# Two graph-network blocks with edge aggregation, global mixing and routed expert feed-forward

A Trainium2 kernel in raw Bass, and a series of changes to it. Each change is traced through the code, then its result is given.

Each engine has its own instruction stream inside one block, and counted semaphores order the streams. Gpsimd sorts the 50000 edges by scattering records into `records_d`, then gathers source rows into the eight-slot ring `g`; the vector engine builds row matrices in `oh`, the tensor engine multiplies the two into four PSUM banks, and the vector engine adds the results into `acc`. The first block's expert layer scatters normalized tokens into `xs_d`, runs 56 tiles of 128 tokens through sync loads, tensor-engine matmuls, scalar-engine copies and stores and vector-engine evacuation, and gathers the results from `ys_d`. Tiles alternate between two PSUM banks per stage and, for loads and outputs, four SBUF slots, and several semaphores receive initial credits so that the first waits of a loop pass. Three more aggregation passes and a second expert layer follow before sync writes `vals` to the output.

## The inputs

The reference program's inputs, by name, type and shape:

~~~text
x: float32 [3125, 256]
src: int32 [50000]
dst: int32 [50000]
edge_weight: float32 [50000]
L0_gnn_weight: float32 [256, 256]
L0_mix_W_qk: float32 [2, 256, 256]
L0_mix_b_qk: float32 [2, 256]
L0_mix_W_v: float32 [256, 256]
L0_mix_b_v: float32 [256]
L0_mix_gamma: float32 [256]
L0_mix_beta: float32 [256]
L0_ffn_router_w: float32 [32, 256]
L0_ffn_router_b: float32 [32]
L0_ffn_W1: float32 [32, 256, 64]
L0_ffn_b1: float32 [32, 64]
L0_ffn_W2: float32 [32, 64, 256]
L0_ffn_b2: float32 [32, 256]
L1_gnn_W_in: float32 [256, 256]
L1_gnn_b_in: float32 [256]
L1_gnn_W_agg: float32 [3, 256, 256]
L1_gnn_W_self: float32 [3, 256, 256]
L1_gnn_b_hid: float32 [3, 256]
L1_gnn_W_out: float32 [256, 256]
L1_gnn_b_out: float32 [256]
L1_mix_W_qkv: float32 [256, 768]
L1_mix_b_qkv: float32 [768]
L1_mix_W_out: float32 [256, 256]
L1_mix_b_out: float32 [256]
L1_ffn_Wr: float32 [256, 8]
L1_ffn_br: float32 [8]
L1_ffn_W1: float32 [8, 256, 512]
L1_ffn_b1: float32 [8, 512]
L1_ffn_W2: float32 [8, 512, 256]
L1_ffn_b2: float32 [8, 256]
L1_ffn_gamma: float32 [256]
L1_ffn_beta: float32 [256]
~~~

## The kernel

This version passes the check below. Parts that the changes do not touch are left out, as marked.

~~~python
from contextlib import ExitStack
import concourse.bass as bass
from concourse import mybir
F32 = mybir.dt.float32
BF16 = mybir.dt.bfloat16
I32 = mybir.dt.int32
U32 = mybir.dt.uint32
ALU = mybir.AluOpType
ACT = mybir.ActivationFunctionType
AX = mybir.AxisListType.X
P = 128
N, D, E = 3125, 256, 50000
KD = D // P
T = -(-N // P)
TAIL = N - (T - 1) * P
NP = T * P
EC = -(-E // P)
EREST = E - (EC - 1) * P
U = 16
NT = -(-((E + T * (P - 1)) // P) // U) * U
RING = 8
SLOTS = 4
AW = D + 1
EX, H0 = 32, 64
FT = -(-((N + EX * (P - 1)) // P) // 4) * 4
EX1, H1 = 8, 512
J1 = 2 * H1 // P
EPS = 1e-5
CAPACITY = float(-(-N * 5 // (4 * EX1)))
CH = [(c * 512, min(512, N - c * 512)) for c in range(-(-N // 512))]
CHP = [(c * 512, min(512, NP - c * 512)) for c in range(-(-NP // 512))]
TG = [(0, 7), (7, 7), (14, 6), (20, 5)]
def gps_kernel(nc, x, src, dst, edge_weight, gnn0_W, mix0_Wqk, mix0_bqk, mix0_Wv, mix0_bv, mix0_gamma,
# ... lines 34 to 36 left out
    records_d = nc.dram_tensor("records_d", [P, NT, 3], F32).ap()
    rows_d = nc.dram_tensor("rows_d", [NP, D], F32).ap()
    xs_d = nc.dram_tensor("xs_d", [FT * P, D], F32).ap()
    ys_d = nc.dram_tensor("ys_d", [FT * P, D], F32).ap()
    with ExitStack() as ctx:
        def sb(name, shape, dt=F32):
            return ctx.enter_context(nc.sbuf_tensor(name, shape, dt))
        sems = {}
        def sem(name):
            if name not in sems:
                sems[name] = ctx.enter_context(nc.semaphore(name))
            return sems[name]
        x_sb = sb("x_sb", [P, T, D])
        rows = sb("rows", [P, T, D])
        xT = sb("xT", [P, KD, NP])
        hT = sb("hT", [P, KD, NP])
        vals = sb("vals", [P, T, D])
        accF = sb("accF", [P, (T + 1) * AW])
        acc = accF[:, :].rearrange("p (t w) -> p t w", w=AW)
        recs = sb("recs", [P, NT, 3])
        wA = sb("wA", [P, 4096])
        wB = sb("wB", [P, 2048])
        gF = sb("gF", [P, RING * AW])
        g = gF[:, :].rearrange("p (s w) -> p s w", w=AW)
        oh = sb("oh", [P, RING, P])
        xt = sb("xt", [P, 2, KD, P])
        idx = sb("idx", [P, U], I32)
        srt = sb("srt", [P, U, 3])
        misc = sb("misc", [P, 1280])
        rowb = misc[0:1, :]
        bins = misc[32:33, 0:NT].bitcast(I32)
        iotaT = misc[32:33, NT:2 * NT]
        ident = sb("ident", [P, P])
        tri = sb("tri", [P, P])
        ones = sb("ones", [P, P])
        iota = sb("iota", [P, P])
        rowok = sb("rowok", [P, 1])
        rowid = sb("rowid", [P, 1])
        small = sb("small", [P, 768])
        stats = sb("stats", [P, T, 6])
        mv = sb("mv", [P, T, 2])
        ln = sb("ln", [P, 4, T])
        bcast = sb("bcast", [P, D])
        banks = [ctx.enter_context(nc.psum_tensor(f"bank{i}", [P, 512], F32)) for i in range(8)]
        def cols(a, n):
            return small[:, a:a + n]
# ... lines 83 to 94 left out
        block = ctx.enter_context(nc.Block())
        ohs = accF[:, 0:T * EC // 2 + 1].bitcast(BF16)[:, 0:T * EC].rearrange("p (b j) -> p b j", j=EC)
        o = T * EC // 2 + 2
        srcI, dstI, wE, tmpI = (accF[:, o + EC * i:o + EC * (i + 1)] for i in range(4))
        srcI, dstI, tmpI = srcI.bitcast(I32), dstI.bitcast(I32), tmpI.bitcast(I32)
        EP = EC + 1
# ... lines 101 to 133 left out
        def pt(ap):
            return ap.rearrange("(t p) d -> p t d", p=P)
        def kp(ap):
            return ap.rearrange("(k p) n -> p k n", p=P)
        def row(ap):
            return ap.rearrange("(a n) -> a n", a=1)
        def tw(t):
            return P if t < T - 1 else TAIL
        @block.sync
        def _(sp):
            ld = sem("edges_loaded")
            sp.wait_ge(sem("edge_pad_set"), 3)
            for tile, a in ((srcI, src), (dstI, dst), (wE, edge_weight)):
                sp.dma_start(tile[:, 0:EC - 1], a[0:(EC - 1) * P].rearrange("(p j) -> p j", p=P)).then_inc(ld, 16)
                sp.dma_start(tile[0:EREST, EC - 1:EC],
                             a[(EC - 1) * P:E].rearrange("(p j) -> p j", j=1)).then_inc(ld, 16)
            sp.wait_ge(sem("x_pad_set"), 1)
            sp.dma_start(x_sb[:, 0:T - 1, :], pt(x[0:(T - 1) * P, :])).then_inc(sem("x_loaded"), 16)
# ... lines 152 to 155 left out
            sp.dma_start(Wk, kp(mix0_Wqk[1])).then_inc(w, 16)
            sp.dma_start(Wq, kp(mix0_Wqk[0])).then_inc(w, 16)
            sp.dma_start(colb[:, 0:2], mix0_bqk[1].rearrange("(k p) -> p k", p=P), allow_slow_non_contiguous=True).then_inc(w, 16)
            sp.dma_start(colb[:, 2:4], mix0_bqk[0].rearrange("(k p) -> p k", p=P), allow_slow_non_contiguous=True).then_inc(w, 16)
            sp.dma_start(colb[:, 4:6], mix0_gamma.rearrange("(k p) -> p k", p=P), allow_slow_non_contiguous=True).then_inc(w, 16)
            sp.dma_start(colb[:, 6:8], mix0_beta.rearrange("(k p) -> p k", p=P), allow_slow_non_contiguous=True).then_inc(w, 16)
            sp.dma_start(bcast[:, :], row(mix0_bv).to_broadcast([P, D])).then_inc(w, 16)
            sp.dma_start(rw, ffn0_rw).then_inc(w, 16)
            sp.dma_start(rowb[0:1, 0:EX], row(ffn0_rb)).then_inc(w, 16)
            sp.wait_ge(sem("recs_empty"), 1)
            sp.dma_start(records_d, recs[:, :, :]).then_inc(sem("records_emptied"), 16)
            for a, n in TG:
                sp.wait_ge(sem("rows_ready"), a + n)
                sp.dma_start(pt(rows_d)[:, a:a + n, :], rows[:, a:a + n, :]).then_inc(sem("rows_stored"), 16)
            sp.wait_ge(sem("sort_half0"), 16 * (8 * (EC // U) + EC % U))
            sp.wait_ge(sem("sort_half1"), 16 * 8 * (EC // U))
            sp.dma_start(recs[:, :, :], records_d).then_inc(sem("recs_loaded"), 16)
            sp.wait_ge(sem("acc_zero"), 1)
            xs_flat = xs_d.rearrange("(p a) d -> p (a d)", p=P)
            q = FT * D // 4
            for i in range(4):
                sp.dma_start(xs_flat[:, i * q:(i + 1) * q], accF[:, 0:q]).then_inc(sem("xs_zeroed"), 16)
            sp.wait_ge(sem("tokens_scattered"), 16 * T)
            sp.wait_ge(sem("expert_table"), 1)
            with sp.Fori(0, FT // 4) as it:
                for s in range(4):
                    sp.wait_ge(sem("f_y_done"), it * 4 + (s + 1))
                    e = sp.value_load(eidx[32:33, bass.ds(it * 4 + s, 1)], min_val=0, max_val=EX - 1)
                    f = sem(f"f_loaded{s}")
                    sp.dma_start(f_x[:, s, :], xs_d[bass.ds((it * 4 + s) * P, P), :]).then_inc(f, 16)
                    sp.dma_start(f_w1[:, s], ffn0_W1[bass.ds(e, 1)].rearrange("a (k p) n -> p (a k) n", p=P)).then_inc(f, 16)
                    sp.dma_start(f_w2[:, s, :], ffn0_W2[bass.ds(e, 1)].rearrange("a p n -> (a p) n")).then_inc(f, 16)
                    sp.dma_start(f_b1[:, s:s + 1], ffn0_b1[bass.ds(e, 1)].rearrange("a (p j) -> (a p) j", j=1)).then_inc(f, 16)
                    sp.dma_start(f_b2[:, s, :], ffn0_b2[bass.ds(e, 1)]).then_inc(f, 16)
            w = sem("w_block1")
            sp.wait_ge(sem("f_y_done"), 4 + FT)
            sp.dma_start(Wio[:, 0], kp(gnn1_Win)).then_inc(w, 16)
            sp.dma_start(Wio[:, 1], kp(gnn1_Wout)).then_inc(w, 16)
# ... lines 194 to 203 left out
            for l in range(3):
                if l > 0:
                    sp.wait_ge(sem("self_ready"), l)
                    sp.wait_ge(sem("agg_gathered"), l + 1)
                else:
                    sp.wait_ge(sem("v_bias_used"), 1)
                sp.dma_start(bcast[:, :], row(gnn1_bhid[l]).to_broadcast([P, D])).then_inc(sem("bhid_loaded"), 16)
# ... lines 211 to 220 left out
            for k in range(2):
                e = sp.value_load(eidx[0:1, k:k + 1], min_val=0, max_val=EX1 - 1)
                sp.dma_start(W1c[:, k], ffn1_W1[bass.ds(e, 1)].rearrange("a (k p) n -> p (a k) n", p=P)).then_inc(w, 16)
                sp.dma_start(W2c[:, k * J1 // 2:(k + 1) * J1 // 2, :],
                             ffn1_W2[bass.ds(e, 1)].rearrange("a (j p) n -> p (a j) n", p=P)).then_inc(w, 16)
                sp.dma_start(colb[:, k * J1 // 2:(k + 1) * J1 // 2],
                             ffn1_b1[bass.ds(e, 1)].rearrange("a (j p) -> p (a j)", p=P),
                             allow_slow_non_contiguous=True).then_inc(w, 16)
                sp.dma_start(rowb[0:1, k * D:(k + 1) * D], ffn1_b2[bass.ds(e, 1)]).then_inc(w, 16)
            for t in range(T):
                sp.wait_ge(sem("out_ready"), t + 1)
                sp.dma_start(out[t * P:t * P + tw(t), :], vals[0:tw(t), t, :]).then_inc(sem("out_stored"), 16)
            sp.wait_ge(sem("out_stored"), 16 * T)
            sp.wait_ge(sem("rows_stored"), 16 * 4 * len(TG))
            sp.wait_ge(sem("xs_zeroed"), 64)
        @block.gpsimd
        def _(pool):
            c = sem("consts")
            nc.gpsimd.iota(iota[:, :], pattern=[[1, P]], base=0, channel_multiplier=0,
                           allow_small_or_imprecise_dtypes=True).then_inc(c, 1)
            pool.wait_ge(c, 1)
            nc.gpsimd.iota(iotaT, pattern=[[1, NT]], base=0, channel_multiplier=0,
                           allow_small_or_imprecise_dtypes=True).then_inc(c, 1)
            pool.wait_ge(c, 2)
            nc.gpsimd.iota(rowid[:, :], pattern=[[0, 1]], base=0, channel_multiplier=1,
                           allow_small_or_imprecise_dtypes=True).then_inc(c, 1)
            nc.gpsimd.memset(ones[:, :], 1.0).then_inc(c, 1)
# ... lines 248 to 253 left out
            nc.gpsimd.tensor_scalar(rowok[:, :], rowid[:, :], float(TAIL), None, ALU.is_lt).then_inc(c, 1)
            copied = sem("sort_copied")
            def fill(h, j):
                nc.gpsimd.tensor_copy(idx[:, 8 * h:8 * h + 8], addr[:, bass.ds(j, 8)]).then_inc(copied, 1)
                nc.gpsimd.tensor_copy(srt[:, 8 * h:8 * h + 8, :], edge[:, bass.ds(j, 8), :]).then_inc(copied, 1)
            def scatter(u, rows_n, half):
                pool.indirect_dma_start(records_d.rearrange("p t c -> (p t) c"),
                                        bass.IndirectOffsetOnAxis(ap=idx[0:rows_n, u:u + 1], axis=0),
                                        srt[0:rows_n, u, :], None).then_inc(sem(f"sort_half{half}"), 16)
            pool.wait_ge(sem("records_emptied"), 16)
            pool.wait_ge(sem("edge_slots"), 1)
            fill(0, 0)
            with pool.Fori(0, EC // U) as it:
                pool.wait_ge(copied, it * 4 + 2)
                for u in range(8):
                    pool.sem_inc(sem("sort_turn"))
                    scatter(u, P, 0)
                pool.wait_ge(sem("sort_half1"), it * 128)
                fill(1, it * U + 8)
                pool.wait_ge(copied, it * 4 + 4)
                for u in range(8, 16):
                    pool.sem_inc(sem("sort_turn"))
                    scatter(u, P, 1)
                pool.wait_ge(sem("sort_half0"), it * 128 + 128)
                fill(0, it * U + 16)
            pool.wait_ge(copied, 4 * (EC // U) + 2)
            for u in range(EC % U):
                scatter(u, P if u < EC % U - 1 else EREST, 0)
            pool.wait_ge(sem("sort_half0"), 16 * (8 * (EC // U) + EC % U))
            nc.gpsimd.memset(gF[:, :], 1.0).then_inc(sem("g_ones"), 1)
            def gathers(a):
                pool.wait_ge(sem("rows_stored"), 16 * len(TG) * (a + 1))
                with pool.Fori(0, NT // U) as it:
                    for h in range(2):
                        n = it * U + (a * NT + 8 * h)
                        pool.wait_ge(sem("product"), n + 8)
                        nc.gpsimd.tensor_copy(idx[:, 8 * h:8 * h + 8], recs[:, bass.ds(it * U + 8 * h, 8), 0])\
                            .then_inc(sem("gather_idx"), 1)
                        pool.wait_ge(sem("gather_idx"), it * 2 + (a * NT // 8 + h + 1))
                        for u in range(8 * h, 8 * h + 8):
                            pool.wait_ge(sem("product"), it * U + (a * NT + u + 1 + U - RING))
                            pool.sem_inc(sem("gather_turn"))
                            pool.indirect_dma_start(g[:, u % RING, 0:D], None, rows_d,
                                                    bass.IndirectOffsetOnAxis(ap=idx[:, u:u + 1], axis=0))\
                                .then_inc(sem(f"gathered{u % RING}"), 16)
                pool.wait_ge(sem("product"), U + (a + 1) * NT)
                pool.sem_inc(sem("agg_gathered"))
            pool.wait_ge(sem("recs_loaded"), 16)
            pool.wait_ge(sem("g_ones"), 1)
            gathers(0)
            pool.wait_ge(sem("xs_zeroed"), 64)
            pool.wait_ge(sem("pos_ready"), 1)
            for t in range(T):
                pool.indirect_dma_start(xs_d, bass.IndirectOffsetOnAxis(ap=posI[0:tw(t), t:t + 1], axis=0),
                                        rows[0:tw(t), t, :], None).then_inc(sem("tokens_scattered"), 16)
            for s in range(4):
                pool.wait_ge(sem(f"f_stored{s}"), 16 * FT // 4)
            for t in range(T):
                pool.indirect_dma_start(vals[0:tw(t), t, :], None, ys_d,
                                        bass.IndirectOffsetOnAxis(ap=posI[0:tw(t), t:t + 1], axis=0))\
                    .then_inc(sem("tokens_back"), 16)
            pool.wait_ge(sem("pos_ready"), 1)
            nc.gpsimd.memset(gF[:, :], 1.0).then_inc(sem("g_ones"), 1)
            pool.wait_ge(sem("g_ones"), 2)
            for a in range(1, 4):
                gathers(a)
        @block.scalar
        def _(act):
            step = [0]
            def link(ins):
                step[0] += 1
                ins.then_inc(sem("act_step"), 1)
                act.wait_ge(sem("act_step"), step[0])
            def sqrt_of(k):
                act.wait_ge(sem("var_ready"), k + 1)
                nc.scalar.sqrt(ln[:, 1, :], ln[:, 0, :]).then_inc(sem("sqrt_ready"), 1)
            def take_transposed(s, dest):
                for t in range(T):
                    act.wait_ge(sem("tr_done"), s * T + t + 1)
                    nc.scalar.copy(dest[:, :, t * P:(t + 1) * P],
                                   banks[t % 2][:, 0:2 * P].rearrange("p (k n) -> p k n", k=KD))\
                        .then_inc(sem("tr_taken"), 1)
            def take_linearT(first, chunks, dest, bias):
                for e in range(KD):
                    for c, (a, n) in enumerate(chunks):
                        i = e * len(chunks) + c
                        act.wait_ge(sem("lt_done"), first + i + 1)
                        nc.scalar.activation(dest[:, e, a:a + n], banks[2 + i % 2][:, 0:n], ACT.Identity,
                                             bias=bias[:, e:e + 1]).then_inc(sem("lt_taken"), 1)
# ... lines 343 to 359 left out
                nc.scalar.copy(WqT[:, k, :], banks[k][:, 0:D]).then_inc(sem("wqT_taken"), 1)
            act.wait_ge(sem("mx_done"), KD + 1)
            for k in range(KD):
                nc.scalar.copy(Mx[:, k, :], banks[2 + k][:, 0:D]).then_inc(sem("mx_taken"), 1)
            nc.scalar.copy(rowb[0:1, 256:512], banks[6][0:1, 0:D]).then_inc(sem("mx_taken"), 1)
            act.wait_ge(sem("rwT_done"), 1)
            nc.scalar.copy(rwT, banks[0][:, 0:2 * EX].rearrange("p (k n) -> p k n", k=KD)).then_inc(sem("rwT_taken"), 1)
            sqrt_of(1)
            take_transposed(1, xT)
            with act.Fori(0, FT // 4) as it:
                for s in range(4):
                    act.wait_ge(sem("f_xt_done"), it * 4 + (s + 1))
                    act.wait_ge(sem("f_h_done"), it * 4 + (s + 1))
                    nc.scalar.copy(f_xT[:, s % 2], banks[s % 2][:, 0:2 * P].rearrange("p (k n) -> p k n", k=KD))\
                        .then_inc(sem("f_xt_taken"), 1)
                    act.wait_ge(sem("f_h_done"), it * 4 + (s + 3))
                    act.wait_ge(sem("f_o_done"), it * 4 + (s + 1))
                    nc.scalar.activation(f_h[:, s % 2, :], banks[2 + s % 2][0:H0, 0:P], ACT.Relu,
                                         bias=f_b1[:, s:s + 1]).then_inc(sem("f_h_taken"), 1)
                    act.wait_ge(sem("f_y_ready"), it * 4 + (s + 1))
                    act.dma_start(ys_d[bass.ds((it * 4 + s) * P, P), :], f_y[:, s, :]).then_inc(sem(f"f_stored{s}"), 16)
            sqrt_of(2)
            take_transposed(2, xT)
            take_linearT(KD * len(CH), CHP, hT, colb[:, 8:10])
            for t in range(T):
# ... lines 385 to 388 left out
                if t >= 1:
                    act.wait_ge(sem("kv_done"), t)
                link(nc.scalar.activation(oh[:, 0:2, :].rearrange("p a b -> p (a b)"), banks[2][:, D:2 * D], ACT.Square,
                                          bias=negm[:, 2 * t + 1:2 * t + 2]))
                nc.scalar.copy(oh[:, 2:4, :].rearrange("p a b -> p (a b)"), banks[3][:, 0:D]).then_inc(sem("v_ready"), 1)
                link(nc.scalar.mul(oh[:, 0:2, :].rearrange("p a b -> p (a b)"),
                                   oh[:, 0:2, :].rearrange("p a b -> p (a b)"), qk[:, 2 * t + 1:2 * t + 2]))
                nc.scalar.square(oh[:, 4:6, :].rearrange("p a b -> p (a b)"),
                                 oh[:, 0:2, :].rearrange("p a b -> p (a b)")).then_inc(sem("k2_ready"), 1)
                act.wait_ge(sem("q2_ready"), t + 1)
                nc.scalar.activation(oh[:, 6:8, :].rearrange("p a b -> p (a b)"), rows[:, t, :], ACT.Square,
                                     accum_out=q4[:, t:t + 1]).then_inc(sem("q4_ready"), 1)
                act.wait_ge(sem("vT_done"), t + 1)
# ... lines 402 to 443 left out
        def _(dve):
            step = [0]
            V = nc.vector
            def link(ins):
                step[0] += 1
                ins.then_inc(sem("dve_step"), 1)
                dve.wait_ge(sem("dve_step"), step[0])
            def layer_norm(k, source, dest, ready):
# ... lines 452 to 464 left out
            def newton(r, v, tmp):
                link(V.tensor_tensor(tmp, r, r, ALU.mult))
                link(V.tensor_tensor(tmp, tmp, v, ALU.mult))
                link(V.tensor_scalar(tmp, tmp, -0.5, 1.5, ALU.mult, ALU.add))
                link(V.tensor_tensor(r, r, tmp, ALU.mult))
            V.memset(srcI[:, EC - 1:EC], T * P).then_inc(sem("edge_pad_set"), 1)
            V.memset(dstI[:, EC - 1:EC], 0).then_inc(sem("edge_pad_set"), 1)
            V.memset(wE[:, EC - 1:EC], 0.0).then_inc(sem("edge_pad_set"), 1)
            V.memset(x_sb[:, T - 1, :], 0.0).then_inc(sem("x_pad_set"), 1)
            link(V.memset(recs[:, :, :], 0.0))
            V.memset(recs[:, :, 1], -1.0).then_inc(sem("recs_empty"), 1)
            V.memset(oneF, 1.0)
            V.memset(addr[:, EC:EP], 0.0)
# ... lines 478 to 489 left out
            def slots_of(nb, pre, total, k):
                dve.wait_ge(sem("bin_counts"), k + 1)
                link(V.tensor_scalar(cntI[:, 0:nb], total, float(P - 1), None, ALU.add))
                link(V.tensor_scalar(cntI[:, 0:nb], cntI[:, 0:nb], 7, None, ALU.logical_shift_right))
                link(V.tensor_copy(cnt[:, 0:nb], cntI[:, 0:nb]))
                link(V.tensor_tensor_scan(endt[:, 0:nb], ones[:, 0:nb], cnt[:, 0:nb], 0.0, ALU.mult, ALU.add))
                link(V.tensor_tensor(off[:, 0:nb], endt[:, 0:nb], cnt[:, 0:nb], ALU.subtract))
                link(V.tensor_scalar(off[:, 0:nb], off[:, 0:nb], float(P), -1.0, ALU.mult, ALU.add))
                link(V.tensor_tensor(off[:, 0:nb], off[:, 0:nb], pre, ALU.add))
# ... lines 499 to 506 left out
            link(V.tensor_scalar(tmpI, tmpI, 7, None, ALU.logical_shift_right))
            V.scalar_tensor_tensor(posF, srcI, float(NT), tmpI, ALU.mult, ALU.add).then_inc(sem("edge_slots"), 1)
            dve.wait_ge(sem("edge_slots"), 1)
            dve.wait_ge(sem("consts"), 8)
            q = NT // 4
            cmp = accF[32:33, 0:q * T].rearrange("p (t b) -> p t b", b=T)
            for i in range(4):
                link(V.tensor_tensor(cmp, iotaT[:, i * q:(i + 1) * q].unsqueeze(2).to_broadcast([1, q, T]),
                                     endt[32:33, 0:T].unsqueeze(1).to_broadcast([1, q, T]), ALU.is_ge))
                link(V.tensor_reduce(accF[32:33, q * T:q * T + q], cmp, AX, ALU.add))
                link(V.tensor_copy(bins[:, i * q:(i + 1) * q], accF[32:33, q * T:q * T + q]))
            dve.wait_ge(sem("x_loaded"), 32)
            layer_norm(0, x_sb, rows, "normed")
            V.memset(accF[:, :], 0.0).then_inc(sem("acc_zero"), 1)
            dve.wait_ge(sem("w_block0"), 11 * 16)
            for t in range(T):
# ... lines 523 to 526 left out
            dve.wait_ge(sem("lin_taken"), T)
            dve.sem_inc(sem("v_bias_used"))
            dve.wait_ge(sem("lt_taken"), KD * len(CH))
            for k in range(KD):
# ... lines 531 to 547 left out
                link(V.tensor_scalar(bn[:, k, :], bn[:, k, :], bnmv[:, 2 * k:2 * k + 1], bnt[:, 4 + k:5 + k],
                                     ALU.subtract, ALU.mult))
                V.tensor_scalar(bn[:, k, :], bn[:, k, :], colb[:, 4 + k:5 + k], colb[:, 6 + k:7 + k],
                                ALU.mult, ALU.add).then_inc(sem("bn_ready"), 1)
            for t in range(T):
                dve.wait_ge(sem("lin_done"), T + t + 1)
                V.tensor_tensor(x_sb[:, t, :], x_sb[:, t, :], banks[4 + t % 2][:, 0:D], ALU.add)\
                    .then_inc(sem("lin_taken"), 1)
            def aggregate(a):
                with dve.Fori(0, NT // U) as it:
                    for h in range(2):
                        for u in range(8 * h, 8 * h + 8):
                            dve.wait_ge(sem("product"), it * U + (a * NT + u + 1 + U - RING))
                            at = recs[:, bass.ds(it * U + u, 1), 1]
                            if a == 0:
                                ins = V.tensor_scalar(oh[:, u % RING, :], iota[:, :], at,
                                                      recs[:, bass.ds(it * U + u, 1), 2], ALU.is_equal, ALU.mult)
                            else:
                                ins = V.tensor_scalar(oh[:, u % RING, :], iota[:, :], at, None, ALU.is_equal)
                            ins.then_inc(sem("row_matrix"), 1)
                        for u in range(8 * h, 8 * h + 8):
                            tile = dve.value_load(bins[:, bass.ds(it * U + u, 1)], min_val=0, max_val=T)
                            dve.wait_ge(sem("product"), it * U + (a * NT + u + 1 + U))
                            dve.wait_ge(sem("summed"), it * U + (a * NT + u + SLOTS))
                            to = acc[:, bass.ds(tile, 1), :].rearrange("p a b -> p (a b)")
                            V.tensor_tensor(to, to, banks[4 + u % SLOTS][:, 0:AW], ALU.add).then_inc(sem("summed"), 1)
                dve.wait_ge(sem("summed"), (a + 1) * NT + SLOTS)
            dve.wait_ge(sem("recs_loaded"), 16)
            dve.wait_ge(sem("xs_zeroed"), 64)
            aggregate(0)
            link(V.tensor_tensor(x_sb[:, :, :], x_sb[:, :, :], acc[:, 0:T, 0:D], ALU.add))
            dve.wait_ge(sem("rows_stored"), 16 * len(TG))
            layer_norm(1, x_sb, rows, "normed")
            for t in range(T):
                dve.wait_ge(sem("lin_done"), 2 * T + t + 1)
                V.tensor_copy(r_lg[:, t, :], banks[4 + t % 2][:, 0:EX]).then_inc(sem("lin_taken"), 1)
            dve.wait_ge(sem("lin_taken"), 3 * T)
            for t in range(T):
                link(V.max(out=r_m8[:, t, :], in_=r_lg[:, t, :]))
                link(V.max_index(out=r_i8[:, t, :], in_max=r_m8[:, t, :], in_values=r_lg[:, t, :]))
            link(V.tensor_copy(r_eid, r_i8[:, :, 0]))
            link(V.tensor_tensor(r_oh, iota[:, 0:EX].unsqueeze(2).to_broadcast([P, EX, T]),
                                 r_eid.unsqueeze(1).to_broadcast([P, EX, T]), ALU.is_equal))
            link(V.tensor_scalar(r_oh[:, :, T - 1], r_oh[:, :, T - 1], rowok[:, :], None, ALU.mult))
            V.tensor_reduce(rowtot[:, 0:EX], r_oh, AX, ALU.add).then_inc(sem("edge_rowtot"), 1)
# ... lines 593 to 602 left out
            for i in range(4):
                n = FT // 4
                ce = wB[32:33, 0:n * EX].rearrange("p (t b) -> p t b", b=EX)
                link(V.tensor_tensor(ce, iotaT[:, i * n:(i + 1) * n].unsqueeze(2).to_broadcast([1, n, EX]),
                                     endt[32:33, 0:EX].unsqueeze(1).to_broadcast([1, n, EX]), ALU.is_ge))
                link(V.tensor_reduce(top[32:33, i * n:(i + 1) * n], ce, AX, ALU.add))
            V.tensor_scalar(eidx[32:33, 0:FT], top[32:33, 0:FT], float(EX - 1), None, ALU.min).then_inc(sem("expert_table"), 1)
            dve.sem_inc(sem("f_y_done"), 4)
            with dve.Fori(0, FT // 4) as it:
                for s in range(4):
                    dve.wait_ge(sem("f_o_done"), it * 4 + (s + 3))
                    for_store = sem(f"f_stored{s}")
                    dve.wait_ge(for_store, it * 16)
                    V.tensor_scalar(f_y[:, s, :], banks[4 + s % 2][:, 0:D], 0.0, None, ALU.max)\
                        .then_inc(sem("f_y_ready"), 1)
                    dve.wait_ge(sem("f_y_ready"), it * 4 + (s + 1))
                    dve.sem_inc(sem("f_y_done"))
            dve.wait_ge(sem("tokens_back"), 16 * T)
            link(V.tensor_tensor(x_sb[:, 0:T - 1, :], x_sb[:, 0:T - 1, :], vals[:, 0:T - 1, :], ALU.add))
            link(V.tensor_tensor(x_sb[0:TAIL, T - 1, :], x_sb[0:TAIL, T - 1, :], vals[0:TAIL, T - 1, :], ALU.add))
            layer_norm(2, x_sb, rows, "normed")
            dve.wait_ge(sem("tr_done"), 3 * T)
            def rows_and_self(l):
                dve.wait_ge(sem("bhid_loaded"), 16 * (l + 1))
                if l == 0:
                    for s in range(4):
                        dve.wait_ge(sem(f"f_stored{s}"), 16 * FT // 4)
                for t in range(T):
                    b = banks[4 + t % 2]
                    dve.wait_ge(sem("lin_done"), (3 + l) * T + t + 1)
                    V.tensor_copy(rows[:, t, :], b[:, 0:D]).then_inc(sem("rows_ready"), 1)
                    V.tensor_tensor(vals[:, t, :], b[:, D:2 * D], bcast[:, :], ALU.add).then_inc(sem("lin_taken"), 1)
                dve.wait_ge(sem("lin_taken"), (4 + l) * T)
                V.memset(kn[:, 5:6], 0.0).then_inc(sem("self_ready"), 1)
            rows_and_self(0)
            dve.wait_ge(sem("rows_stored"), 16 * 2 * len(TG))
# ... lines 639 to 667 left out
            for k in range(KD):
                V.tensor_scalar(oh[:, 4 + 2 * k:6 + 2 * k, :].rearrange("p a b -> p (a b)"), banks[4 + k][:, 0:D],
                                kn[:, k:k + 1], None, ALU.mult).then_inc(sem("kv_ready"), 1)
            for t in range(T):
# ... lines 672 to 707 left out
            def softmax8(k):
                link(V.tensor_reduce(s1, lg, AX, ALU.max))
                V.tensor_scalar(e8, lg, s1, None, ALU.subtract).then_inc(sem(f"rt_exp{k}"), 1)
                dve.wait_ge(sem(f"rt_exp{k}d"), 1)
                link(V.tensor_reduce(s1, p8, AX, ALU.add))
                link(V.reciprocal(s2, s1))
                link(V.tensor_scalar(p8, p8, s2, None, ALU.mult))
# ... lines 715 to 754 left out
        def _(pe):
            mm, tr = nc.tensor.matmul, nc.tensor.transpose
            def transposes(s):
                for t in range(T):
                    pe.wait_ge(sem("normed"), s * T + t + 1)
                    if s * T + t >= 2:
                        pe.wait_ge(sem("tr_taken"), s * T + t - 1)
                    for k in range(KD):
                        last = tr(banks[t % 2][:, k * P:(k + 1) * P], rows[:, t, k * P:(k + 1) * P], ident[:, :])
                    last.then_inc(sem("tr_done"), 1)
            def linear(s, source, W, n, bias=None):
                pe.wait_ge(sem("lin_taken"), s * T) if s else None
                for t in range(T):
                    if t >= 2:
                        pe.wait_ge(sem("lin_taken"), s * T + t - 1)
                    o = banks[4 + t % 2][:, 0:n]
                    if bias is not None:
                        mm(o, ones[0:1, :], bias, start=True, stop=False)
                    for k in range(KD):
                        last = mm(o, source[:, k, t * P:(t + 1) * P], W[:, k, 0:n],
                                  start=k == 0 and bias is None, stop=k == KD - 1)
                    last.then_inc(sem("lin_done"), 1)
            def linearT(first, chunks, W):
                for e in range(KD):
                    for c, (a, n) in enumerate(chunks):
                        i = e * len(chunks) + c
                        if first + i >= 2:
                            pe.wait_ge(sem("lt_taken"), first + i - 1)
                        for k in range(KD):
                            last = mm(banks[2 + i % 2][:, 0:n], W[:, k, e * P:(e + 1) * P], xT[:, k, a:a + n],
                                      start=k == 0, stop=k == KD - 1)
                        last.then_inc(sem("lt_done"), 1)
            def bin_counts(nb, k):
                pe.wait_ge(sem("edge_rowtot"), k + 1)
                mm(banks[7][:, 0:nb], tri[:, :], rowtot[:, 0:nb], start=True, stop=True)
                mm(banks[7][:, 32:32 + nb], ones[:, :], rowtot[:, 0:nb], start=True, stop=True)\
                    .then_inc(sem("bin_counts"), 1)
# ... lines 792 to 830 left out
            for k in range(KD):
                last = tr(banks[0][:, k * EX:(k + 1) * EX], rw[:, k * P:(k + 1) * P], ident[0:EX, 0:EX])
            last.then_inc(sem("rwT_done"), 1)
            pe.wait_ge(sem("mx_taken"), KD + 1)
            linear(1, xT, Mx, D, rowb[0:1, 256:512])
            def products(a):
                with pe.Fori(0, NT // U) as it:
                    for u in range(U):
                        pe.wait_ge(sem(f"gathered{u % RING}"), it * 32 + (16 * (a * NT // RING + u // RING + 1)))
                        pe.wait_ge(sem("row_matrix"), it * U + (a * NT + u + 1))
                        pe.wait_ge(sem("summed"), it * U + (a * NT + u + 1))
                        mm(banks[4 + u % SLOTS][:, 0:AW], oh[:, u % RING, :], g[:, u % RING, :],
                           start=True, stop=True).then_inc(sem("product"), 1)
            pe.wait_ge(sem("lin_taken"), 2 * T)
            pe.sem_inc(sem("product"), U)
            pe.sem_inc(sem("summed"), SLOTS)
            products(0)
            pe.wait_ge(sem("rwT_taken"), 1)
            transposes(1)
            pe.wait_ge(sem("tr_taken"), 2 * T)
            linear(2, xT, rwT, EX, rowb[0:1, 0:EX])
            bin_counts(EX, 1)
            pe.sem_inc(sem("f_h_done"), 2)
            pe.sem_inc(sem("f_o_done"), 2)
            pe.wait_ge(sem("lin_taken"), 3 * T)
            with pe.Fori(0, FT // 4) as it:
                for s in range(4):
                    b = s % 2
                    pe.wait_ge(sem(f"f_loaded{s}"), it * 80 + 80)
                    pe.wait_ge(sem("f_xt_taken"), it * 4 + s)
                    for k in range(KD):
                        last = tr(banks[b][:, k * P:(k + 1) * P], f_x[:, s, k * P:(k + 1) * P], ident[:, :])
                    last.then_inc(sem("f_xt_done"), 1)
                    pe.wait_ge(sem("f_xt_taken"), it * 4 + (s + 1))
                    for k in range(KD):
                        last = mm(banks[2 + b][0:H0, 0:P], f_w1[:, s, k, :], f_xT[:, b, k, :],
                                  start=k == 0, stop=k == KD - 1)
                    last.then_inc(sem("f_h_done"), 1)
                    pe.wait_ge(sem("f_h_taken"), it * 4 + (s + 1))
                    pe.wait_ge(sem("f_y_done"), it * 4 + (s + 3))
                    mm(banks[4 + b][:, 0:D], ones[0:1, :], f_b2[:, s, :], start=True, stop=False)
                    mm(banks[4 + b][:, 0:D], f_h[:, b, :], f_w2[:, s, :], start=False, stop=True)\
                        .then_inc(sem("f_o_done"), 1)
            transposes(2)
            pe.wait_ge(sem("tr_taken"), 3 * T)
            pe.wait_ge(sem("w_block1"), 14 * 16)
            linearT(KD * len(CH), CHP, Wio[:, 0])
            pe.wait_ge(sem("lt_taken"), KD * (len(CH) + len(CHP)))
            linear(3, hT, Was[:, 0], 2 * D)
            pe.wait_ge(sem("lin_taken"), 4 * T)
            v, k2, k4 = (oh[:, a:a + 2, :].rearrange("p a b -> p (a b)") for a in (2, 0, 4))
            for t in range(T):
                n = tw(t)
# ... lines 884 to 981 left out
_INS = ['x', 'src', 'dst', 'edge_weight', 'L0_gnn_weight', 'L0_mix_W_qk', 'L0_mix_b_qk', 'L0_mix_W_v', 'L0_mix_b_v',
# ... lines 983 to 986 left out
def kernel(**inputs):
# ... lines 988 to 993 left out
    for name in _INS:
        a = _np.ascontiguousarray(inputs[name])
        arrays[f"in_{name}"] = a
        args.append(nc.dram_tensor(f"in_{name}", a.shape, _mybir.dt.from_np(a.dtype), kind="ExternalInput").ap())
    args.append(nc.dram_tensor("out_0", (N, D), F32, kind="ExternalOutput").ap())
# ... lines 999 to 1002 left out
~~~

## The check

Each version is built for the chip and then run in the instruction-level simulator with its race detector on. The run must end, and the outputs must be finite and agree with the reference within bounds. A version can fail by a data race (a PSUM bank conflict among them), a semaphore race, a deadlock, NaN or inf, wrong values, a read of memory that it has not written, or a refusal by the build. The simulator fills memory that was never written with NaN and refuses most reads of bytes that still belong to an earlier tile.

## Change 1, to the kernel above

~~~diff
--- before.py
+++ after.py
@@ -867,7 +867,7 @@
                                   start=k == 0, stop=k == KD - 1)
                     last.then_inc(sem("f_h_done"), 1)
                     pe.wait_ge(sem("f_h_taken"), it * 4 + (s + 1))
-                    pe.wait_ge(sem("f_y_done"), it * 4 + (s + 3))
+                    pe.wait_ge(sem("f_y_done"), it * 4 + s)
                     mm(banks[4 + b][:, 0:D], ones[0:1, :], f_b2[:, s, :], start=True, stop=False)
                     mm(banks[4 + b][:, 0:D], f_h[:, b, :], f_w2[:, s, :], start=False, stop=True)\
                         .then_inc(sem("f_o_done"), 1)
~~~

The change lowers the threshold of the tensor engine's wait on `f_y_done`, ahead of the second matmul of each expert tile, from `it * 4 + (s + 3)` to `it * 4 + s`. Two things are to be checked: whether the vector engine has read `banks[4 + b]` for the tile two back before the matmul overwrites it, and whether the router's logits have left `banks[4]` and `banks[5]` before the first tiles.

Write i for `it * 4 + s`. Tile i uses `banks[4 + b]` with `b = s % 2`, so the bank's previous user is tile i - 2. `f_y_done` starts at 4 and gains 1 per tile, so a threshold of i covers only the reads of tiles up to i - 5. The line above it, `pe.wait_ge(sem("f_h_taken"), it * 4 + (s + 1))`, needs the scalar engine's Relu of tile i. In that engine's stream this Relu follows `act.wait_ge(sem("f_y_ready"), it * 4 + (s + 1))` of tile i - 1, a threshold of i. `f_y_ready` rises when the `V.tensor_scalar` reading `banks[4 + s % 2]` completes, so tiles 0 to i - 1 have been read. The bank is free.

The router's logits leave through `V.tensor_copy(r_lg[:, t, :], banks[4 + t % 2][:, 0:EX])`, each copy adding 1 to `lin_taken`. They are the third group of 25, and the tensor engine passes `pe.wait_ge(sem("lin_taken"), 3 * T)`, a count of 75, ahead of the expert loop. Both banks are therefore empty at tile 0.

Verdict: it passes the check.

Result: the version passed the check.

## Change 2, to the kernel above

~~~diff
--- before.py
+++ after.py
@@ -232,7 +232,6 @@
                 sp.dma_start(out[t * P:t * P + tw(t), :], vals[0:tw(t), t, :]).then_inc(sem("out_stored"), 16)
             sp.wait_ge(sem("out_stored"), 16 * T)
             sp.wait_ge(sem("rows_stored"), 16 * 4 * len(TG))
-            sp.wait_ge(sem("xs_zeroed"), 64)
         @block.gpsimd
         def _(pool):
             c = sem("consts")
@@ -260,7 +259,9 @@
                 pool.indirect_dma_start(records_d.rearrange("p t c -> (p t) c"),
                                         bass.IndirectOffsetOnAxis(ap=idx[0:rows_n, u:u + 1], axis=0),
                                         srt[0:rows_n, u, :], None).then_inc(sem(f"sort_half{half}"), 16)
-            pool.wait_ge(sem("records_emptied"), 16)
+            pool.wait_ge(sem("recs_empty"), 1)
+            pool.dma_start(records_d, recs[:, 0:NT, :]).then_inc(sem("sort_half1"), 16)
+            pool.wait_ge(sem("sort_half1"), 16)
             pool.wait_ge(sem("edge_slots"), 1)
             fill(0, 0)
             with pool.Fori(0, EC // U) as it:
~~~

The change has gpsimd issue a clearing DMA into `records_d`, counted on `sort_half1`, in place of its wait on `records_emptied`, and drops sync's final wait on `xs_zeroed`. Two things are to be checked: whether the waits on `sort_half1` in the sort loop and in sync cover the scatters they guard, and whether every clearing write to `records_d` has landed before the first `scatter`.

`EC // U` is 24, so the half-1 scatters add 24 × 128 = 3072 to `sort_half1`, and the new clearing copy adds 16. In the loop the wait is still `pool.wait_ge(sem("sort_half1"), it * 128)`. At `it = 1` it asks for 128, which the clear and seven scatters supply, so `fill(1, it * U + 8)` may overwrite `idx` and `srt` under the eighth. Sync's threshold of 3072 is short by the same 16. This is a fault, but it needs a second trip.

Sync still issues `sp.dma_start(records_d, recs[:, :, :])` once `recs_empty` reaches 1, and gpsimd issues its own copy into `records_d` on the same condition. Of the two clears, gpsimd then waits only for its own 16; the diff removes the wait on `records_emptied` that held its writes behind sync's. The Trainium skill's page "DMA: Bandwidth & Descriptors" leaves only a waited completion semaphore to order two DMAs. The two clears race, ahead of `edge_slots` and any scatter. Their bytes are identical, harmless alone on a chip, but sync's clear can equally erase scattered records.

Verdict: it fails with a data race.

Result: the version failed with a data race.

~~~text
RaceCondition: Single-core race (core 0)
WRITE(records_d) without proper synchronization with prior op WRITE(records_d) that updates sort_half1 to 16, but this WRITE only waited on sort_half1 >= 0. Both are SDMA packets (numbered per (queue, engine) ring, over the whole run, in the order their producers registered them): prior is packets on SWDGE queue 0 (qPoolDynamic) engines 0,1,2,3,4,5,6,7,8,9,10,11,12,13,14,15 (#0 on engine 0); current is packets on HWDGE queue of SP (qSPDynamicHW) engines 0,1,2,3,4,5,6,7,8,9,10,11,12,13,14,15 (#19 on engine 0): different DMA queues, and nothing but a waited semaphore orders packets across queues [cut]
[cut]
~~~

## Change 3, to the kernel above

~~~diff
--- before.py
+++ after.py
@@ -162,19 +162,17 @@
             sp.dma_start(bcast[:, :], row(mix0_bv).to_broadcast([P, D])).then_inc(w, 16)
             sp.dma_start(rw, ffn0_rw).then_inc(w, 16)
             sp.dma_start(rowb[0:1, 0:EX], row(ffn0_rb)).then_inc(w, 16)
-            sp.wait_ge(sem("recs_empty"), 1)
-            sp.dma_start(records_d, recs[:, :, :]).then_inc(sem("records_emptied"), 16)
             for a, n in TG:
                 sp.wait_ge(sem("rows_ready"), a + n)
                 sp.dma_start(pt(rows_d)[:, a:a + n, :], rows[:, a:a + n, :]).then_inc(sem("rows_stored"), 16)
             sp.wait_ge(sem("sort_half0"), 16 * (8 * (EC // U) + EC % U))
-            sp.wait_ge(sem("sort_half1"), 16 * 8 * (EC // U))
+            sp.wait_ge(sem("sort_half1"), 16 + 16 * 8 * (EC // U))
             sp.dma_start(recs[:, :, :], records_d).then_inc(sem("recs_loaded"), 16)
             sp.wait_ge(sem("acc_zero"), 1)
             xs_flat = xs_d.rearrange("(p a) d -> p (a d)", p=P)
             q = FT * D // 4
             for i in range(4):
-                sp.dma_start(xs_flat[:, i * q:(i + 1) * q], accF[:, 0:q]).then_inc(sem("xs_zeroed"), 16)
+                sp.dma_start(xs_flat[:, i * q:(i + 1) * q], accF[:, 0:q]).then_inc(sem(f"f_stored{i}"), 16)
             sp.wait_ge(sem("tokens_scattered"), 16 * T)
             sp.wait_ge(sem("expert_table"), 1)
             with sp.Fori(0, FT // 4) as it:
@@ -232,7 +230,6 @@
                 sp.dma_start(out[t * P:t * P + tw(t), :], vals[0:tw(t), t, :]).then_inc(sem("out_stored"), 16)
             sp.wait_ge(sem("out_stored"), 16 * T)
             sp.wait_ge(sem("rows_stored"), 16 * 4 * len(TG))
-            sp.wait_ge(sem("xs_zeroed"), 64)
         @block.gpsimd
         def _(pool):
             c = sem("consts")
@@ -260,7 +257,9 @@
                 pool.indirect_dma_start(records_d.rearrange("p t c -> (p t) c"),
                                         bass.IndirectOffsetOnAxis(ap=idx[0:rows_n, u:u + 1], axis=0),
                                         srt[0:rows_n, u, :], None).then_inc(sem(f"sort_half{half}"), 16)
-            pool.wait_ge(sem("records_emptied"), 16)
+            pool.wait_ge(sem("recs_empty"), 1)
+            pool.dma_start(records_d, recs[:, :, :]).then_inc(sem("sort_half1"), 16)
+            pool.wait_ge(sem("sort_half1"), 16)
             pool.wait_ge(sem("edge_slots"), 1)
             fill(0, 0)
             with pool.Fori(0, EC // U) as it:
@@ -268,7 +267,7 @@
                 for u in range(8):
                     pool.sem_inc(sem("sort_turn"))
                     scatter(u, P, 0)
-                pool.wait_ge(sem("sort_half1"), it * 128)
+                pool.wait_ge(sem("sort_half1"), it * 128 + 16)
                 fill(1, it * U + 8)
                 pool.wait_ge(copied, it * 4 + 4)
                 for u in range(8, 16):
@@ -301,13 +300,14 @@
             pool.wait_ge(sem("recs_loaded"), 16)
             pool.wait_ge(sem("g_ones"), 1)
             gathers(0)
-            pool.wait_ge(sem("xs_zeroed"), 64)
+            for s in range(4):
+                pool.wait_ge(sem(f"f_stored{s}"), 16)
             pool.wait_ge(sem("pos_ready"), 1)
             for t in range(T):
                 pool.indirect_dma_start(xs_d, bass.IndirectOffsetOnAxis(ap=posI[0:tw(t), t:t + 1], axis=0),
                                         rows[0:tw(t), t, :], None).then_inc(sem("tokens_scattered"), 16)
             for s in range(4):
-                pool.wait_ge(sem(f"f_stored{s}"), 16 * FT // 4)
+                pool.wait_ge(sem(f"f_stored{s}"), 16 + 16 * FT // 4)
             for t in range(T):
                 pool.indirect_dma_start(vals[0:tw(t), t, :], None, ys_d,
                                         bass.IndirectOffsetOnAxis(ap=posI[0:tw(t), t:t + 1], axis=0))\
@@ -366,6 +366,7 @@
             nc.scalar.copy(rwT, banks[0][:, 0:2 * EX].rearrange("p (k n) -> p k n", k=KD)).then_inc(sem("rwT_taken"), 1)
             sqrt_of(1)
             take_transposed(1, xT)
+            act.sem_inc(sem("f_xt_taken"), 1)
             with act.Fori(0, FT // 4) as it:
                 for s in range(4):
                     act.wait_ge(sem("f_xt_done"), it * 4 + (s + 1))
@@ -573,7 +574,8 @@
                             V.tensor_tensor(to, to, banks[4 + u % SLOTS][:, 0:AW], ALU.add).then_inc(sem("summed"), 1)
                 dve.wait_ge(sem("summed"), (a + 1) * NT + SLOTS)
             dve.wait_ge(sem("recs_loaded"), 16)
-            dve.wait_ge(sem("xs_zeroed"), 64)
+            for s in range(4):
+                dve.wait_ge(sem(f"f_stored{s}"), 16)
             aggregate(0)
             link(V.tensor_tensor(x_sb[:, :, :], x_sb[:, :, :], acc[:, 0:T, 0:D], ALU.add))
             dve.wait_ge(sem("rows_stored"), 16 * len(TG))
@@ -611,8 +613,7 @@
             with dve.Fori(0, FT // 4) as it:
                 for s in range(4):
                     dve.wait_ge(sem("f_o_done"), it * 4 + (s + 3))
-                    for_store = sem(f"f_stored{s}")
-                    dve.wait_ge(for_store, it * 16)
+                    dve.wait_ge(sem(f"f_stored{s}"), it * 16 + 16)
                     V.tensor_scalar(f_y[:, s, :], banks[4 + s % 2][:, 0:D], 0.0, None, ALU.max)\
                         .then_inc(sem("f_y_ready"), 1)
                     dve.wait_ge(sem("f_y_ready"), it * 4 + (s + 1))
@@ -626,7 +627,7 @@
                 dve.wait_ge(sem("bhid_loaded"), 16 * (l + 1))
                 if l == 0:
                     for s in range(4):
-                        dve.wait_ge(sem(f"f_stored{s}"), 16 * FT // 4)
+                        dve.wait_ge(sem(f"f_stored{s}"), 16 + 16 * FT // 4)
                 for t in range(T):
                     b = banks[4 + t % 2]
                     dve.wait_ge(sem("lin_done"), (3 + l) * T + t + 1)
@@ -857,11 +858,11 @@
                 for s in range(4):
                     b = s % 2
                     pe.wait_ge(sem(f"f_loaded{s}"), it * 80 + 80)
-                    pe.wait_ge(sem("f_xt_taken"), it * 4 + s)
+                    pe.wait_ge(sem("f_xt_taken"), it * 4 + (s + 1))
                     for k in range(KD):
                         last = tr(banks[b][:, k * P:(k + 1) * P], f_x[:, s, k * P:(k + 1) * P], ident[:, :])
                     last.then_inc(sem("f_xt_done"), 1)
-                    pe.wait_ge(sem("f_xt_taken"), it * 4 + (s + 1))
+                    pe.wait_ge(sem("f_xt_taken"), it * 4 + (s + 2))
                     for k in range(KD):
                         last = mm(banks[2 + b][0:H0, 0:P], f_w1[:, s, k, :], f_xT[:, b, k, :],
                                   start=k == 0, stop=k == KD - 1)
~~~

The change moves the clearing of `records_d` to gpsimd, folds `records_emptied` into `sort_half1` and `xs_zeroed` into `f_stored0` to `f_stored3`, and adds one scalar-engine increment of `f_xt_taken`. Two things are to be checked: whether every wait on `sort_half1` and `f_stored{s}` counts the 16 added by clearing, and whether the tensor engine's `f_xt_taken` thresholds still name the copies they guard.

The clear adds 16 to `sort_half1` and gpsimd waits for it. The loop's `it * 128 + 16` is that clear plus eight scatters per finished trip; sync's 16 + 3072 is the full total. Each `xs_d` clear adds 16 to its own `f_stored{i}`, and 14 trips of stores add 224. The waits for 16, ahead of the token scatters and `aggregate(0)`, can be met only by clears, because sync loads expert tiles after `tokens_scattered`. The vector engine's `it * 16 + 16` means the clear and `it` stores, and `16 + 16 * FT // 4` is 240, the whole count. Sync's dropped wait is covered through `tokens_scattered`.

`f_xt_taken` now holds one credit plus one per copy. At tile i, the threshold i + 1 before the transposes means copies 0 to i - 1, including tile i - 2's read of `banks[b]`. Before the matmul the threshold is i + 2. The scalar engine's next copy would need `f_xt_done` at i + 2, not yet raised, so only i + 1 copies can exist, and the threshold needs every one. `f_xT[:, b]` therefore holds tile i.

Verdict: it passes the check.

Result: the version passed the check.

## Change 4, to the kernel above

~~~diff
--- before.py
+++ after.py
@@ -307,7 +307,7 @@
                 pool.indirect_dma_start(xs_d, bass.IndirectOffsetOnAxis(ap=posI[0:tw(t), t:t + 1], axis=0),
                                         rows[0:tw(t), t, :], None).then_inc(sem("tokens_scattered"), 16)
             for s in range(4):
-                pool.wait_ge(sem(f"f_stored{s}"), 16 * FT // 4)
+                pool.wait_ge(sem(f"f_stored{s}"), 16 + 16 * FT // 4)
             for t in range(T):
                 pool.indirect_dma_start(vals[0:tw(t), t, :], None, ys_d,
                                         bass.IndirectOffsetOnAxis(ap=posI[0:tw(t), t:t + 1], axis=0))\
@@ -366,6 +366,7 @@
             nc.scalar.copy(rwT, banks[0][:, 0:2 * EX].rearrange("p (k n) -> p k n", k=KD)).then_inc(sem("rwT_taken"), 1)
             sqrt_of(1)
             take_transposed(1, xT)
+            act.sem_inc(sem("f_xt_taken"), 1)
             with act.Fori(0, FT // 4) as it:
                 for s in range(4):
                     act.wait_ge(sem("f_xt_done"), it * 4 + (s + 1))
~~~

The change raises gpsimd's wait on each `f_stored{s}` before the `ys_d` gathers by 16 and adds one scalar-engine increment of `f_xt_taken` ahead of the expert loop. Two things are to be checked: whether the tensor engine's waits on `f_xt_taken` still mean that `f_xT[:, b]` holds the current tile, and whether `f_stored{s}` receives enough increments to reach `16 + 16 * FT // 4`.

`act.sem_inc(sem("f_xt_taken"), 1)` raises the semaphore before the expert loop, and each copy into `f_xT` adds 1. At tile 0 the tensor engine transposes into `banks[0]`, raises `f_xt_done`, and reaches `pe.wait_ge(sem("f_xt_taken"), it * 4 + (s + 1))`, a threshold of 1. The extra increment alone meets it, so the matmul reading `f_xT[:, b, k, :]` may start. The scalar engine's copy into `f_xT[:, 0]` waits for `f_xt_done` at 1, which the transposes give, and `f_h_done` at 1, which `pe.sem_inc(sem("f_h_done"), 2)` gives. Neither wait covers tile 0's matmul. Its read and the copy's write of the same slot are unordered: a data race, in which a chip can also multiply stale contents.

The store `act.dma_start(ys_d[...` adds 16 to each `f_stored{s}` in each of `FT // 4 = 14` trips, 224 in all, while gpsimd now asks for 240. This second fault would park gpsimd ahead of the `ys_d` gathers and starve the vector engine's wait on `tokens_back`. It bites only after all 56 tiles; the race is met at the first.

Verdict: it fails with a data race.

Result: the version failed with a data race.

~~~text
RaceCondition: Single-core race (core 0)
WRITE(accF) without proper synchronization with prior op READ(accF) which is PE instruction #863, but this WRITE is only synchronized with PE instructions through #862.
Prior Instruction I-8270 :  PE Matmult wait:S[f_xt_taken]>=R[PE_tmp_8267] out=[dt.float32@bank2_set:[[512, 64], [1, 128]]] in=[dt.float32@accF_set+3588:[[6682, 128], [1, 128]], dt.float32@accF_set+1024:[[6682, 128], [1, 64]]] start_tensor_calc=True stop_tensor_calc=False tile_size=(128, 64) tile_position=(0, 0) 
Current Instruction I-1586 : ACT TensorCopy wait:S[f_h_done]>=R[Activation_tmp_1582] out=[dt.float32@accF_set+3588:[[6682, 128], [1, 256]]] in=[dt.float32@bank0_set:[[512, 128], [1, 256]]]  update:S[f_xt_taken]++1
~~~

## Change 5, on top of change 3

~~~diff
--- before.py
+++ after.py
@@ -20,6 +20,7 @@
 NT = -(-((E + T * (P - 1)) // P) // U) * U
 RING = 8
 SLOTS = 4
+AHEAD = 4
 AW = D + 1
 EX, H0 = 32, 64
 FT = -(-((N + EX * (P - 1)) // P) // 4) * 4
@@ -53,7 +54,7 @@
         vals = sb("vals", [P, T, D])
         accF = sb("accF", [P, (T + 1) * AW])
         acc = accF[:, :].rearrange("p (t w) -> p t w", w=AW)
-        recs = sb("recs", [P, NT, 3])
+        recs = sb("recs", [P, NT + AHEAD, 3])
         wA = sb("wA", [P, 4096])
         wB = sb("wB", [P, 2048])
         gF = sb("gF", [P, RING * AW])
@@ -167,7 +168,7 @@
                 sp.dma_start(pt(rows_d)[:, a:a + n, :], rows[:, a:a + n, :]).then_inc(sem("rows_stored"), 16)
             sp.wait_ge(sem("sort_half0"), 16 * (8 * (EC // U) + EC % U))
             sp.wait_ge(sem("sort_half1"), 16 + 16 * 8 * (EC // U))
-            sp.dma_start(recs[:, :, :], records_d).then_inc(sem("recs_loaded"), 16)
+            sp.dma_start(recs[:, 0:NT, :], records_d).then_inc(sem("recs_loaded"), 16)
             sp.wait_ge(sem("acc_zero"), 1)
             xs_flat = xs_d.rearrange("(p a) d -> p (a d)", p=P)
             q = FT * D // 4
@@ -258,7 +259,7 @@
                                         bass.IndirectOffsetOnAxis(ap=idx[0:rows_n, u:u + 1], axis=0),
                                         srt[0:rows_n, u, :], None).then_inc(sem(f"sort_half{half}"), 16)
             pool.wait_ge(sem("recs_empty"), 1)
-            pool.dma_start(records_d, recs[:, :, :]).then_inc(sem("sort_half1"), 16)
+            pool.dma_start(records_d, recs[:, 0:NT, :]).then_inc(sem("sort_half1"), 16)
             pool.wait_ge(sem("sort_half1"), 16)
             pool.wait_ge(sem("edge_slots"), 1)
             fill(0, 0)
@@ -555,23 +556,24 @@
                 V.tensor_tensor(x_sb[:, t, :], x_sb[:, t, :], banks[4 + t % 2][:, 0:D], ALU.add)\
                     .then_inc(sem("lin_taken"), 1)
             def aggregate(a):
+                def row_matrix(u, at, weight):
+                    if a == 0:
+                        ins = V.tensor_scalar(oh[:, u % RING, :], iota[:, :], at, weight, ALU.is_equal, ALU.mult)
+                    else:
+                        ins = V.tensor_scalar(oh[:, u % RING, :], iota[:, :], at, None, ALU.is_equal)
+                    ins.then_inc(sem("row_matrix"), 1)
+                for u in range(AHEAD):
+                    row_matrix(u, recs[:, u, 1:2], recs[:, u, 2:3])
                 with dve.Fori(0, NT // U) as it:
-                    for h in range(2):
-                        for u in range(8 * h, 8 * h + 8):
-                            dve.wait_ge(sem("product"), it * U + (a * NT + u + 1 + U - RING))
-                            at = recs[:, bass.ds(it * U + u, 1), 1]
-                            if a == 0:
-                                ins = V.tensor_scalar(oh[:, u % RING, :], iota[:, :], at,
-                                                      recs[:, bass.ds(it * U + u, 1), 2], ALU.is_equal, ALU.mult)
-                            else:
-                                ins = V.tensor_scalar(oh[:, u % RING, :], iota[:, :], at, None, ALU.is_equal)
-                            ins.then_inc(sem("row_matrix"), 1)
-                        for u in range(8 * h, 8 * h + 8):
-                            tile = dve.value_load(bins[:, bass.ds(it * U + u, 1)], min_val=0, max_val=T)
-                            dve.wait_ge(sem("product"), it * U + (a * NT + u + 1 + U))
-                            dve.wait_ge(sem("summed"), it * U + (a * NT + u + SLOTS))
-                            to = acc[:, bass.ds(tile, 1), :].rearrange("p a b -> p (a b)")
-                            V.tensor_tensor(to, to, banks[4 + u % SLOTS][:, 0:AW], ALU.add).then_inc(sem("summed"), 1)
+                    for u in range(U):
+                        dve.wait_ge(sem("product"), it * U + (a * NT + u + AHEAD + 1 + U - RING))
+                        row_matrix(u + AHEAD, recs[:, bass.ds(it * U + (u + AHEAD), 1), 1],
+                                   recs[:, bass.ds(it * U + (u + AHEAD), 1), 2])
+                        tile = dve.value_load(bins[:, bass.ds(it * U + u, 1)], min_val=0, max_val=T)
+                        dve.wait_ge(sem("product"), it * U + (a * NT + u + 1 + U))
+                        dve.wait_ge(sem("summed"), it * U + (a * NT + u + SLOTS))
+                        to = acc[:, bass.ds(tile, 1), :].rearrange("p a b -> p (a b)")
+                        V.tensor_tensor(to, to, banks[4 + u % SLOTS][:, 0:AW], ALU.add).then_inc(sem("summed"), 1)
                 dve.wait_ge(sem("summed"), (a + 1) * NT + SLOTS)
             dve.wait_ge(sem("recs_loaded"), 16)
             for s in range(4):
@@ -838,7 +840,7 @@
                 with pe.Fori(0, NT // U) as it:
                     for u in range(U):
                         pe.wait_ge(sem(f"gathered{u % RING}"), it * 32 + (16 * (a * NT // RING + u // RING + 1)))
-                        pe.wait_ge(sem("row_matrix"), it * U + (a * NT + u + 1))
+                        pe.wait_ge(sem("row_matrix"), it * U + (a * (NT + AHEAD) + u + 1))
                         pe.wait_ge(sem("summed"), it * U + (a * NT + u + 1))
                         mm(banks[4 + u % SLOTS][:, 0:AW], oh[:, u % RING, :], g[:, u % RING, :],
                            start=True, stop=True).then_inc(sem("product"), 1)
~~~

The change makes `aggregate` build row matrices `AHEAD` slots early, alternating them with the sums, widens `recs` by `AHEAD` columns, and changes the tensor engine's `row_matrix` threshold to match. Two things are to be checked: whether the columns of `recs` past `NT` hold written values when `row_matrix` reads them, and whether each `oh` slot is free when a prologue, loop or surplus `row_matrix` call writes it.

`recs` now has 416 + 4 = 420 columns. `V.memset(recs[:, :, :], 0.0)` and `V.memset(recs[:, :, 1], -1.0)` cover all of them; the load from `records_d` replaces only `0:NT`. Those memsets precede `recs_empty`, which precedes gpsimd's clear and so `recs_loaded`. At `it = 25`, `u = 12` to 15 read columns 416 to 419, which hold 0 and -1. Each pass builds 420 matrices, and `a * (NT + AHEAD)` steps past the four surplus ones.

Column n uses slot n % 8. In the loop the threshold on `product` is a × 416 + n + 9, and `product` starts with 16, so matmul n - 8 has finished, for surplus columns too. The prologue drops thresholds of a × 416 + 9 to 12. For a ≥ 1, the closing wait on `summed` already implies 16 + a × 416. For pass 0, the vector engine has waited for `lin_done` up to 50, the last matmul before `pe.sem_inc(sem("product"), U)`; matmuls complete in program order, as the Trainium skill's page "TensorE: Matmul & The Clock Gate" states. The dropped waits ordered nothing further.

Verdict: it passes the check.

Result: the version passed the check.
